# A change to a kernel

A Trainium2 kernel in raw Bass. Each change is traced through the code before it is run; then its result is given, and at the end why.

## The inputs

From the reference program:

~~~python
kernel_name = 'mk_vit_tower_postln_d1_tok_img1024_r4_4dbc27'
~~~

The reference program's inputs, by name, type and shape:

~~~text
x: float32 [8, 3, 256, 256]
L0_tok_scharr: float32 [2, 1, 3, 3]
L0_attn_Wq: float32 [256, 256]
L0_attn_bq: float32 [256]
L0_attn_Wk: float32 [256, 256]
L0_attn_bk: float32 [256]
L0_attn_Wv: float32 [256, 256]
L0_attn_bv: float32 [256]
L0_ffn_Wr: float32 [256, 8]
L0_ffn_W1: float32 [8, 256, 1024]
L0_ffn_W2: float32 [8, 1024, 256]
~~~

## The kernel

This version passes the check below. Parts that the changes do not touch are left out, as marked.

~~~python
from contextlib import ExitStack
import numpy as np
import concourse.bass as bass
from concourse import mybir
P = 128
ALU = mybir.AluOpType
ACT = mybir.ActivationFunctionType
AX_X = mybir.AxisListType.X
F32 = mybir.dt.float32
F32R = mybir.dt.float32r
BF16 = mybir.dt.bfloat16
U32 = mybir.dt.uint32
GRAY = (0.2989, 0.587, 0.114)
EPS = 1e-5
MASKED = -3.0e38
CAP_FACTOR = 1.25
NOWHERE = 1 << 20
def vit_tower_kernel(
    nc: bass.Bass,
    x: bass.AP,
    scharr: bass.AP,
    Wq: bass.AP,
# ... lines 23 to 31 left out
):
    B, CH, S, D = x.shape
    E, _, F = W1.shape
    DC, SC, FC = D // P, S // P, F // P
    T = B * S
    CAP = int(CAP_FACTOR * T / E)
    TAPS = 3
    GR = P // TAPS
    GO = GR - TAPS + 1
    GROUPS = -(-S // GO)
    HALF_GROUPS = (P + 1 - GR) // GO + 1
    PAD_ROWS = (GROUPS - 1) * GO + GR
    PAD_COLS = D + TAPS - 1
    ROW = D + 2
    SLOTS = [(i, min(P, CAP - i)) for i in range(0, CAP, P)]
    NS = len(SLOTS)
    LAST_TILES = ((0,), tuple(range(1, NS)))
    SCALE = float(D) ** -0.5
    assert D == 2 * P and S == 2 * P and CH == 3 and F % P == 0
    dispatched = nc.dram_tensor("dispatched", [E * CAP, ROW], F32, kind="Internal").ap()
    padded = nc.dram_tensor("padded", [B, PAD_ROWS, PAD_COLS], F32, kind="Internal").ap()
    out_rows = out.rearrange("b s d -> (b s) d")
    with ExitStack() as ctx:
        def sb(name, shape, dt=F32):
            return ctx.enter_context(nc.sbuf_tensor(name, shape, dt))
        def sem(name):
            return ctx.enter_context(nc.semaphore(name))
        bank = [ctx.enter_context(nc.psum_tensor(f"bank{i}", [P, 512], F32)) for i in range(8)]
        LOGITS, COUNTS, VALUES = 0, SC * E, P
# ... lines 61 to 65 left out
        TAP_COLS = 2 * TAPS * TAPS - (TAPS - 1)
# ... lines 67 to 79 left out
        bvb = sb("bvb", [P, D])
# ... lines 81 to 83 left out
        WCOLS = DC * F + FC * D
        PIECE = WCOLS // 4
# ... lines 86 to 88 left out
        VCOLS = D + 2
        attn_hi = w_hi[:, 1, :]
        attn_lo = w_lo[:, 1, :]
        def halves(start, *dims):
            n = int(np.prod(dims))
            names = "abc"[:len(dims)]
            cut = f"p ({' '.join(names)}) -> p {' '.join(names)}"
            sizes = dict(zip(names, dims))
            return [t[:, start:start + n].rearrange(cut, **sizes) for t in (attn_hi, attn_lo)]
# ... lines 98 to 102 left out
        PIX, SHIFTED, EIN = 2 * CH * SC * D, 2 * GROUPS * D, E * NS * ROW
# ... lines 104 to 133 left out
        TR = 3
# ... lines 135 to 166 left out
        bias_in = sem("bias_in")
        consts_in = sem("consts_in")
        attn_w_in = sem("attn_w_in")
        w_in = [sem(f"w_in{i}") for i in range(2)]
# ... lines 171 to 186 left out
        dve_step = sem("dve_step")
# ... lines 188 to 195 left out
        xnat_done = sem("xnat_done")
# ... lines 197 to 243 left out
        BLANKS = 4
        KB = E * CAP // P // BLANKS
        AHEAD_CONV, AHEAD_GRAY = 2, 4
        L = B - 1
        SPLIT_AT, SPLIT_EARLY = 4, 2
        def route_bank(b):
            return bank[4] if b < L - 1 else bank[b - (L - 1)]
        @block.sync
        def _(sp):
            def load_picture(b):
                if b >= 2:
                    sp.wait_ge(gray_ready, b - 1)
                sp.dma_start(pix[:, b % 2].rearrange("p c s d -> p (c s) d"),
                             x[b].rearrange("c (s p) d -> p (c s) d", p=P)).then_inc(pix_in[b % 2], 16)
            def store_gray(b):
                sp.wait_ge(gray_ready, b + 1)
                sp.dma_start(padded[b, 1:1 + S, :].rearrange("(s p) d -> p s d", p=P), gray[:, b % 2]
                             ).then_inc(gray_out[b % 2], 16)
            def load_groups(b, first, end, signal):
                for dx in range(TAPS):
                    src = bass.AP(padded.tensor, padded[b, first * GO, dx].offset,
                                  [[PAD_COLS, GR], [GO * PAD_COLS, end - first], [1, D]])
                    sp.dma_start(shifted[dx * GR:(dx + 1) * GR, b % 2, first:end], src).then_inc(signal, 16)
            def load_shifted(b):
                sp.wait_ge(gray_out[b % 2], 16 * (b // 2 + 1))
                if b >= 2:
                    sp.wait_ge(conv_done, DC * (b - 1))
                load_groups(b, 0, GROUPS, shifted_in[b % 2])
            def load_first(e):
                if e >= 2:
                    sp.wait_ge(w_lo_ready, 4 * (e - 1))
                sp.dma_start(w_raw[:, e % 2, 0:DC * F].rearrange("p (c f) -> p c f", c=DC),
                             W1[e].rearrange("(c p) f -> p c f", p=P)).then_inc(w_in[e % 2], 16)
            def load_second(e):
                sp.dma_start(w_raw[:, e % 2, DC * F:WCOLS].rearrange("p (c d) -> p c d", c=FC),
                             W2[e].rearrange("(c p) d -> p c d", p=P)).then_inc(w_in[e % 2], 16)
            def store_lone(b):
                sp.wait_ge(lone_ready, b + 1)
                sp.dma_start(out_rows[b * S:(b + 1) * S].rearrange("(s p) d -> p s d", p=P), lone[:, b % 2]
                             ).then_inc(lone_out[b % 2], 16)
            def fill_table(k):
                sp.dma_start(dispatched_w[:, k * KB:(k + 1) * KB, :],
                             blank[:, :].unsqueeze(1).broadcast_to([P, KB, ROW])).then_inc(blanked, 16)
            sp.dma_start(pix[:, 0, :, 0, :], x[0, :, 0:P, :].rearrange("c p d -> p c d")).then_inc(first_pix, 16)
            sp.dma_start(pix[:, 0, :, 1, :], x[0, :, P:S, :].rearrange("c p d -> p c d")).then_inc(pix_in[0], 16)
            for dx in range(TAPS):
                src = bass.AP(scharr.tensor, dx, [[0, GR], [1, TAP_COLS]])
                sp.dma_start(taps[dx * GR:(dx + 1) * GR], src).then_inc(taps_in, 16)
            sp.wait_ge(pool_const, 1)
            sp.dma_start(padded[:, 0, :], zeros[0:B, :]).then_inc(frame_out, 16)
            sp.dma_start(padded[:, 1 + S:PAD_ROWS, :].rearrange("b r c -> r b c"),
                         zeros[0:PAD_ROWS - 1 - S, :].unsqueeze(1).broadcast_to(
                             [PAD_ROWS - 1 - S, B, PAD_COLS])).then_inc(frame_out, 16)
            sp.dma_start(wv[:, :, :], Wv.rearrange("(c p) d -> p c d", p=P)).then_inc(attn_w_in, 16)
            sp.dma_start(wq[:, :, :], Wq.rearrange("(p c) d -> p c d", c=DC)).then_inc(attn_w_in, 16)
            sp.dma_start(wk[:, :, :], Wk.rearrange("(p c) d -> p c d", c=DC)).then_inc(attn_w_in, 16)
            sp.wait_ge(first_gray, 1)
            sp.dma_start(padded[0, 1:1 + P, :], gray[:, 0, 0]).then_inc(first_out, 16)
            sp.wait_ge(gray_ready, 1)
            sp.dma_start(padded[0, 1 + P:1 + S, :], gray[:, 0, 1]).then_inc(gray_out[0], 16)
            sp.dma_start(bqc[:, :], bq.rearrange("(p c) -> p c", c=DC)).then_inc(bias_in, 16)
            sp.dma_start(bkc[:, :], bk.rearrange("(p c) -> p c", c=DC)).then_inc(bias_in, 16)
            sp.wait_ge(frame_out, 32)
            sp.wait_ge(first_out, 16)
            load_groups(0, 0, HALF_GROUPS, first_shifted)
            sp.wait_ge(gray_out[0], 16)
            load_groups(0, HALF_GROUPS, GROUPS, shifted_in[0])
            load_picture(1)
            load_picture(2)
            sp.dma_start(bvb[:, :], bv.rearrange("(o d) -> o d", o=1).broadcast_to([P, D])).then_inc(consts_in, 16)
            sp.dma_start(wr[:, :, :], Wr.rearrange("(c p) e -> p c e", p=P)).then_inc(consts_in, 16)
            sp.wait_ge(pool_const, 2)
            for b in range(1, AHEAD_GRAY):
                store_gray(b)
                load_picture(b + 2)
                if b < AHEAD_CONV:
                    load_shifted(b)
            for i in range(B + 2):
                if i >= 0 and i + AHEAD_CONV < B:
                    load_shifted(i + AHEAD_CONV)
                if i < 2:
                    fill_table(2 * i)
                    fill_table(2 * i + 1)
                elif i < 6:
                    load_first((i - 2) // 2) if i % 2 == 0 else load_second((i - 2) // 2)
                if i >= 2:
                    store_lone(i - 2)
                if i + AHEAD_GRAY < B:
                    store_gray(i + AHEAD_GRAY)
                if i + AHEAD_GRAY + 2 < B:
                    load_picture(i + AHEAD_GRAY + 2)
            for i in range(TR):
                sp.wait_ge(rows_out[i], 16 * SC * len(range(i, B, TR)))
            full = CAP // P
            for e in range(E):
                sp.dma_start(ein[:, e, 0:full, :],
                             dispatched[e * CAP:e * CAP + full * P].rearrange("(j p) r -> p j r", p=P)
                             ).then_inc(ein_in[e], 16)
                sp.dma_start(ein[0:CAP - full * P, e, full, :],
                             dispatched[e * CAP + full * P:(e + 1) * CAP]).then_inc(ein_in[e], 16)
            for e in range(2, E):
                load_first(e)
                load_second(e)
            for i in range(2):
                sp.wait_ge(lone_out[i], 16 * (B // 2))
                sp.wait_ge(z_out[i], 16 * NS * (E // 2))
        @block.gpsimd
        def _(pool):
            steps = [0]
            def step(ins):
                steps[0] += 1
                ins.then_inc(pool_step, 1)
            def settle():
                pool.wait_ge(pool_step, steps[0])
            def link(ins):
                step(ins)
                settle()
            step(pool.memset(gray[:, :, :, 0:1], 0.0))
            step(pool.memset(gray[:, :, :, PAD_COLS - 1:PAD_COLS], 0.0))
            step(pool.memset(tap_mask[:, :, :], 0.0))
            pool.memset(zeros[:, :], 0.0).then_inc(pool_const, 1)
            settle()
            for dx in range(TAPS):
                link(pool.affine_select(out=tap_mask[0:TAPS * GR], in_=tap_mask[0:TAPS * GR],
                                        compare_op=ALU.not_equal, fill=1.0, base=-dx * GR,
                                        pattern=[[-1, TAPS], [-1, GO]], channel_multiplier=1))
            link(pool.memset(blank[:, :], 0.0))
            pool.memset(blank[:, D + 1:D + 2].bitcast(U32), NOWHERE).then_inc(pool_const, 1)
# ... lines 372 to 389 left out
            def tokens(b):
                pool.wait_ge(edges_ready, DC * (b + 1))
                if b >= 2:
                    pool.wait_ge(scores_done, b - 1)
                pool.tensor_tensor(xT[:, b % 2], edges_abs[:, :, 0, :], edges_abs[:, :, 1, :], ALU.add
                                   ).then_inc(xT_ready, 1)
            def tokens_low(b):
                pool.wait_ge(xT_hi_ready, b + 1)
                pool.tensor_tensor(xT_lo[:, b % 2], xT[:, b % 2], xT_hi[:, b % 2].bitcast(F32), ALU.subtract
                                   ).then_inc(xT_lo_ready, 1)
            def scale_rows(b):
                pool.wait_ge(var_ready, b + 1)
                if b >= 2:
                    pool.wait_ge(t_ready, SC * (b - 1))
                link(pool.tensor_tensor(rstd[:, b % 2], ve[:, :], minus_half[:, 0:SC], ALU.pow))
                pool.tensor_tensor(nmr[:, b % 2], nmean[:, :], rstd[:, b % 2], ALU.mult).then_inc(rstd_ready, 1)
            def number_rows(b):
                if b >= TR:
                    pool.wait_ge(rows_out[b % TR], 16 * SC * (b // TR))
                step(pool.tensor_copy(trow[:, b % TR, :, D + 1:D + 2].bitcast(U32),
                                      token_id[:, SC * b:SC * b + SC].unsqueeze(2)))
            def scale_lone(b):
                link(pool.tensor_tensor(v2[:, :], rstd[:, b % 2], rstd[:, b % 2], ALU.mult))
                link(pool.tensor_tensor(v2n[:, :], v2[:, :], mv[:, :, 1], ALU.mult))
                link(pool.tensor_scalar(v2e[:, :], v2n[:, :], 1.0, EPS / 4, ALU.mult, ALU.add))
                if b >= 2:
                    pool.wait_ge(lone_ready, b - 1)
                pool.tensor_tensor(lone_scale[:, b % 2], v2e[:, :], minus_half[:, 0:SC], ALU.pow
                                   ).then_inc(lone_scale_ready, 1)
            def exp_bias(b):
                pool.wait_ge(nmax_ready, SC * (b + 1))
                pool.wait_ge(rowc_ready, b + 1)
                if b >= 1:
                    pool.wait_ge(probs_ready, b)
                link(pool.tensor_tensor(nfull[:, :], nmax[:, :], rowc[:, :], ALU.subtract))
                pool.tensor_tensor(nbias[:, :], nfull[:, :], rowc[:, :], ALU.add).then_inc(nbias_ready, 1)
            def scatter(b):
                pool.wait_ge(slot_ready, b + 1)
                pool.wait_ge(factor_ready, b + 1)
                settle()
                if b == 0:
                    pool.wait_ge(blanked, 16 * BLANKS)
                for s in range(SC):
                    pool.indirect_dma_start(
                        dispatched, bass.IndirectOffsetOnAxis(ap=slot[:, b % TR, s:s + 1], axis=0),
                        trow[:, b % TR, s, :], None, bounds_check=E * CAP - 1, oob_is_err=False
                    ).then_inc(rows_out[b % TR], 16)
            def split_low(n):
                e, k = divmod(n, 4)
                c = slice(k * PIECE, (k + 1) * PIECE)
                pool.wait_ge(w_hi_ready, n + 1)
                pool.tensor_tensor(w_lo[:, e % 2, c], w_raw[:, e % 2, c], w_hi[:, e % 2, c].bitcast(F32),
                                   ALU.subtract).then_inc(w_lo_ready, 1)
# ... lines 443 to 501 left out
        def _(act):
            def scale_red(b):
                act.wait_ge(pix_in[b % 2], 16 * (b // 2 + 1))
                if b >= 2:
                    act.wait_ge(gray_ready, b - 1)
                act.activation(red[:, b % 2], pix[:, b % 2, 0], ACT.Copy, scale=GRAY[0]).then_inc(red_ready, 1)
            def edges(b):
                if b >= 1:
                    act.wait_ge(xT_ready, b)
                for c in range(DC):
                    act.wait_ge(conv_done, DC * b + c + 1)
                    act.activation(edges_abs[:, c].rearrange("p f s -> p (f s)"), bank[c][:, :], ACT.Abs
                                   ).then_inc(edges_ready, 1)
            def tokens_high(b):
                act.wait_ge(xT_ready, b + 1)
                if b >= 2:
                    act.wait_ge(scores_done, b - 1)
                act.activation(xT_hi[:, b % 2], xT[:, b % 2], ACT.Copy).then_inc(xT_hi_ready, 1)
            def project_keys(b):
                act.wait_ge(y_done, b + 1)
                if b >= 1:
                    act.wait_ge(scores_done, b)
                for c in range(DC):
                    ins = act.activation(yT_hi[:, c, :], bank[3][:, c * S:(c + 1) * S], ACT.Identity,
                                         bias=key_bias[:, c:c + 1])
                ins.then_inc(yT_hi_ready, 1)
            def project_values(b):
                act.wait_ge(v_done, b + 1)
                if b >= 2:
                    act.wait_ge(attn_done, b - 1)
                act.activation(val[:, b % 2, 0, :], bank[3][:, 0:D], ACT.Copy)
                act.activation(val[:, b % 2, 1, :], bank[4][:, VALUES:VALUES + D], ACT.Copy)
            def row_constant(b):
                if b >= 1:
                    act.wait_ge(nbias_ready, b)
                for s, (at, o) in enumerate(((3, D), (4, VALUES + D))):
                    ins = act.activation(rowc[:, s:s + 1], bank[at][:, o:o + 1], ACT.Identity,
                                         bias=bias_dot[:, 0:1], scale=SCALE)
                ins.then_inc(rowc_ready, 1)
            def probs(b):
                act.wait_ge(nbias_ready, b + 1)
                if b >= 1:
                    act.wait_ge(pT_done, b)
                for s in range(SC):
                    n = (s + 1) * P
                    ins = act.activation(prob[:, s, 0:n], score[:, s, 0:n], ACT.Exp, bias=nbias[:, s:s + 1],
                                         scale=-1.0, accum_out=psumr[:, b % 2, s:s + 1])
                ins.then_inc(probs_ready, 1)
            def prob_t(b):
                act.wait_ge(pT_done, b + 1)
                if b >= 1:
                    act.wait_ge(attn_done, b)
                act.activation(probT[:, :], bank[7][:, 0:S + P], ACT.Copy).then_inc(probT_ready, 1)
            def norm_rows(b):
                act.wait_ge(rstd_ready, b + 1)
                if b >= TR:
                    act.wait_ge(rows_out[b % TR], 16 * SC * (b // TR))
                    act.wait_ge(tT_done, b - TR + 1)
                for s in range(SC):
                    act.activation(trow[:, b % TR, s, 0:D], resid[:, b % 2, s, :], ACT.Identity,
                                   bias=nmr[:, b % 2, s:s + 1], scale=rstd[:, b % 2, s:s + 1]).then_inc(t_ready, 1)
            def norm_lone(b):
                act.wait_ge(lone_scale_ready, b + 1)
                act.wait_ge(t_ready, SC * (b + 1))
                if b >= 2:
                    act.wait_ge(lone_out[b % 2], 16 * (b // 2))
                for s in range(SC):
                    ins = act.activation(lone[:, b % 2, s, :], trow[:, b % TR, s, 0:D], ACT.Copy,
                                         scale=lone_scale[:, b % 2, s:s + 1])
                ins.then_inc(lone_ready, 1)
            def t_t(b):
                act.wait_ge(tT_done, b + 1)
                if b >= 1:
                    act.wait_ge(logits_done, b)
                act.activation(tT[:, :, :].rearrange("p c s -> p (c s)"), bank[2][:, :], ACT.Copy
                               ).then_inc(tT_ready, 1)
            def route_exp(b):
                act.wait_ge(lsub_ready, b + 1)
                act.activation(lexp[:, :, :], lsub[:, :, :], ACT.Exp).then_inc(lexp_ready, 1)
            def split_high(n):
                e, k = divmod(n, 4)
                c = slice(k * PIECE, (k + 1) * PIECE)
                act.wait_ge(w_in[e % 2], 32 * (e // 2 + 1))
                if e >= 2:
                    act.wait_ge(h_used, FC * (e - 1))
                act.activation(w_hi[:, e % 2, c], w_raw[:, e % 2, c], ACT.Copy).then_inc(w_hi_ready, 1)
            act.wait_ge(first_pix, 16)
            act.activation(red[:, 0, 0], pix[:, 0, 0, 0], ACT.Copy, scale=GRAY[0]).then_inc(first_red, 1)
            act.wait_ge(pix_in[0], 16)
            act.activation(red[:, 0, 1], pix[:, 0, 0, 1], ACT.Copy, scale=GRAY[0]).then_inc(red_ready, 1)
            act.wait_ge(setup_mm, 1)
            for c in range(DC):
                ins = act.activation(wvT_hi[:, c, 0:D], bank[2][:, c * D:(c + 1) * D], ACT.Copy)
            ins.then_inc(wv_hi_ready, 1)
            scale_red(1)
            edges(0)
            tokens_high(0)
            scale_red(2)
            scale_red(3)
            act.wait_ge(setup_ev, 2)
            for i in range(L):
                if i >= 2:
                    t_t(i - 2)
                if i >= 1:
                    prob_t(i - 1)
                project_keys(i)
                if i >= 1:
                    tokens_high(i + 1)
                if i >= 2:
                    norm_lone(i - 2)
                    route_exp(i - 2)
                if 0 <= i - SPLIT_AT < SPLIT_EARLY:
                    split_high(i - SPLIT_AT)
                if i >= 1 and i + AHEAD_GRAY < B:
                    scale_red(i + AHEAD_GRAY)
                project_values(i)
                row_constant(i)
                if i >= 1:
                    norm_rows(i - 1)
                if i == L - 1:
                    project_keys(L)
                probs(i)
                if i == 0:
                    edges(1)
                    scale_red(AHEAD_GRAY)
                    tokens_high(1)
                if i + AHEAD_CONV < B:
                    edges(i + AHEAD_CONV)
            t_t(L - 2)
            project_values(L)
            row_constant(L)
            prob_t(L - 1)
            probs(L)
            prob_t(L)
            norm_lone(L - 2)
            norm_rows(L - 1)
            t_t(L - 1)
            route_exp(L - 2)
            norm_rows(L)
            route_exp(L - 1)
            t_t(L)
            norm_lone(L - 1)
            route_exp(L)
            norm_lone(L)
            for n in range(SPLIT_EARLY, 4):
                split_high(n)
            def ein_t(e):
                if e >= 2:
                    act.wait_ge(h_done, FC * (e - 1))
                for c, b in enumerate((3, 7)):
                    act.wait_ge(einT_done, DC * e + c + 1)
                    act.activation(einT_hi[:, e % 2, c, :], bank[b][:, 0:CAP], ACT.Copy).then_inc(einT_hi_ready, 1)
            def hidden(e, j):
                n = FC * e + j
                act.wait_ge(h_done, n + 1)
                if n >= 3:
                    act.wait_ge(h_used, n - 2)
                act.activation(h_hi[:, n % 3, :], bank[n % 3][:, 0:CAP], ACT.Relu).then_inc(h_hi_ready, 1)
            def norm_out(e):
                act.wait_ge(yrstd_ready, e + 1)
                if e >= 2:
                    act.wait_ge(z_out[e % 2], 16 * NS * (e // 2))
                for j, (_, n) in enumerate(SLOTS):
                    ins = act.activation(z[0:n, e % 2, j, :], y[0:n, e % 2, j, :], ACT.Identity,
                                         bias=ynmr[0:n, e % 2, j:j + 1], scale=yrstd[0:n, e % 2, j:j + 1])
                ins.then_inc(z_ready, 1)
            ein_t(0)
            for e in range(E):
                for j in range(FC):
                    hidden(e, j)
                    if e >= 2 and j == 1:
                        norm_out(e - 2)
                    if e >= 1 and j == 0:
                        split_high(4 * e + 3)
                    if e == E - 1 and j == 6:
                        norm_out(e - 1)
                    if e + 1 < E:
                        if j in (3, 4, 7):
                            split_high(4 * (e + 1) + (3, 4, 7).index(j))
                        if j == 5:
                            ein_t(e + 1)
            e = E - 1
            act.wait_ge(z_out[e % 2], 16 * NS * (e // 2))
            for i, tiles in enumerate(LAST_TILES):
                act.wait_ge(yrstd_ready, E + i)
                for j in tiles:
                    n = SLOTS[j][1]
                    act.activation(z[0:n, e % 2, j, :], y[0:n, e % 2, j, :], ACT.Identity,
                                   bias=ynmr[0:n, e % 2, j:j + 1], scale=yrstd[0:n, e % 2, j:j + 1]
                                   ).then_inc(z_ready, 1)
        @block.vector
        def _(dve):
            steps = [0]
            def step(ins):
                steps[0] += 1
                ins.then_inc(dve_step, 1)
            def settle():
                dve.wait_ge(dve_step, steps[0])
            def link(ins):
                step(ins)
                settle()
            def make_gray(b):
                dve.wait_ge(red_ready, b + 1)
                if b == 2:
                    dve.wait_ge(first_out, 16)
                if b >= 2:
                    dve.wait_ge(gray_out[b % 2], 16 * (b // 2))
                link(dve.scalar_tensor_tensor(red[:, b % 2], pix[:, b % 2, 1], GRAY[1], red[:, b % 2],
                                              ALU.mult, ALU.add))
                dve.scalar_tensor_tensor(gray[:, b % 2, :, 1:D + 1], pix[:, b % 2, 2], GRAY[2], red[:, b % 2],
                                         ALU.mult, ALU.add).then_inc(gray_ready, 1)
            K = TAPS * GR
            dve.wait_ge(pool_const, 1)
            for s, (scaled, made) in enumerate(((first_red, first_gray), (red_ready, gray_ready))):
                dve.wait_ge(scaled, 1)
                link(dve.scalar_tensor_tensor(red[:, 0, s], pix[:, 0, 1, s], GRAY[1], red[:, 0, s],
                                              ALU.mult, ALU.add))
                dve.scalar_tensor_tensor(gray[:, 0, s, 1:D + 1], pix[:, 0, 2, s], GRAY[2], red[:, 0, s],
                                         ALU.mult, ALU.add).then_inc(made, 1)
            dve.wait_ge(taps_in, 16 * TAPS)
            dve.wait_ge(pool_const, 2)
            link(dve.tensor_scalar(half_taps[0:K], taps[0:K], 0.5, None, ALU.mult))
            for dy in range(TAPS):
                for f in range(2):
                    tap = (f * TAPS + dy) * TAPS
                    w = half_taps[0:K, tap:tap + 1]
                    if dy == 0:
                        ins = dve.tensor_scalar(band[0:K, f, :], tap_mask[0:K, dy, :], w, None, ALU.mult)
                    else:
                        ins = dve.scalar_tensor_tensor(band[0:K, f, :], tap_mask[0:K, dy, :], w,
                                                       band[0:K, f, :], ALU.mult, ALU.add)
                    if dy < TAPS - 1:
                        step(ins)
                    else:
                        ins.then_inc(band_ready, 1)
                settle()
            def residual_in(b, s):
                if s == 0:
                    dve.wait_ge(xnat_done, b + 1)
                ins = dve.tensor_tensor(xb[:, b % 2, s, :], bank[2][:, s * D:(s + 1) * D], bvb[:, :], ALU.add)
                step(ins) if s < SC - 1 else ins.then_inc(xb_ready, 1)
            def keys_low(b):
                dve.wait_ge(yT_hi_ready, b + 1)
                for c in range(DC):
                    ins = dve.scalar_tensor_tensor(yT_lo[:, c, :], bank[3][:, c * S:(c + 1) * S],
                                                   key_bias[:, c:c + 1], yT_hi[:, c, :].bitcast(F32),
                                                   ALU.add, ALU.subtract)
                    if c < DC - 1:
                        step(ins)
                ins.then_inc(yT_ready, 1)
            def softmax_max(b):
                dve.wait_ge(scores_done, b + 1)
                if b >= 1:
                    dve.wait_ge(probs_ready, b)
                for s in range(SC):
                    n = (s + 1) * P
                    dve.tensor_tensor_reduce(score[:, s, 0:n], bank[6][:, s * S:s * S + n],
                                             causal[:, S - n:S], -SCALE, -MASKED, ALU.add, ALU.min,
                                             nmax[:, s:s + 1]).then_inc(nmax_ready, 1)
            def softmax_sum(b):
                dve.wait_ge(probs_ready, b + 1)
                step(dve.reciprocal(rinv[:, b % 2, :], psumr[:, b % 2, :]))
            def attend(b):
                dve.wait_ge(attn_done, b + 1)
                settle()
                dve.wait_ge(xb_ready, b + 1)
                if b >= 2:
                    dve.wait_ge(t_ready, SC * (b - 1))
                for s in range(SC):
                    dve.scalar_tensor_tensor(resid[:, b % 2, s, :], bank[5][:, s * D:(s + 1) * D],
                                             rinv[:, b % 2, s:s + 1], xb[:, b % 2, s, :], ALU.mult, ALU.add
                                             ).then_inc(resid_ready, 1)
                for s in range(SC):
                    dve.wait_ge(resid_ready, SC * b + s + 1)
                    step(dve.bn_stats(stats[:, s, :], resid[:, b % 2, s, :]))
                if b >= 1:
                    dve.wait_ge(lone_scale_ready, b)
                settle()
                for s in range(SC):
                    step(dve.bn_aggr(mv[:, s, :], stats[:, s, :]))
                settle()
                step(dve.tensor_scalar(nmean[:, :], mv[:, :, 0], -1.0, None, ALU.mult))
                dve.tensor_scalar(ve[:, :], mv[:, :, 1], EPS, None, ALU.add).then_inc(var_ready, 1)
            def route(b):
                dve.wait_ge(logits_done, b + 1)
                logits = route_bank(b)[:, LOGITS:LOGITS + SC * E].rearrange("p (s e) -> p s e", e=E)
                link(dve.tensor_reduce(lmax[:, :], logits, AX_X, ALU.max))
                peak = lmax[:, :].unsqueeze(2).broadcast_to([P, SC, E])
                step(dve.tensor_tensor(hit[:, :, :], logits, peak, ALU.is_equal))
                dve.tensor_tensor(lsub[:, :, :], logits, peak, ALU.subtract).then_inc(lsub_ready, 1)
                settle()
                link(dve.tensor_tensor(hrank[:, :, :], hit[:, :, :], rank[:, :, :], ALU.mult))
                link(dve.tensor_reduce(best[:, b % 2], hrank[:, :, :], AX_X, ALU.max))
                link(dve.tensor_tensor(onehot[:, b % 2], rank[:, :, :],
                                       best[:, b % 2].unsqueeze(2).broadcast_to([P, SC, E]), ALU.is_equal))
                link(dve.tensor_tensor(onehots[:, b + 1, :], onehots[:, b, :], onehot[:, b % 2, 0, :], ALU.add))
                dve.tensor_tensor(onehots[:, b + 1, :], onehots[:, b + 1, :], onehot[:, b % 2, 1, :], ALU.add
                                  ).then_inc(onehot_ready, 1)
                dve.wait_ge(onehot_ready, b + 1)
            def factor(b):
                dve.wait_ge(lexp_ready, b + 1)
                link(dve.tensor_reduce(lsum[:, :], lexp[:, :, :], AX_X, ALU.add))
                dve.reciprocal(trow[:, b % TR, :, D], lsum[:, :]).then_inc(factor_ready, 1)
            def assign(b):
                dve.wait_ge(count_done, b + 1)
                count = route_bank(b)[:, COUNTS:COUNTS + SC * E].rearrange("p (s e) -> p s e", e=E)
                step(dve.tensor_tensor(mine[:, :, :], onehot[:, b % 2], count, ALU.mult))
                step(dve.tensor_scalar(base[:, :], best[:, b % 2], -float(CAP), float(E * CAP - 1),
                                       ALU.mult, ALU.add))
                settle()
                link(dve.tensor_reduce(place[:, :], mine[:, :, :], AX_X, ALU.add))
                step(dve.tensor_scalar(over[:, :], place[:, :], float(CAP), float(NOWHERE), ALU.is_gt, ALU.mult))
                step(dve.tensor_tensor(basep[:, :], base[:, :], place[:, :], ALU.add))
                settle()
                if b >= TR:
                    dve.wait_ge(rows_out[b % TR], 16 * SC * (b // TR))
                dve.tensor_tensor(slot[:, b % TR, :], basep[:, :], over[:, :], ALU.add).then_inc(slot_ready, 1)
            dve.wait_ge(setup_mm, 2)
            link(dve.tensor_copy(wqk_hi.rearrange("p a b -> p (a b)"), bank[3][:, :]))
            dve.tensor_tensor(wqk_lo.rearrange("p a b -> p (a b)"), bank[3][:, :],
                              wqk_hi.bitcast(F32).rearrange("p a b -> p (a b)"), ALU.subtract
                              ).then_inc(setup_ev, 1)
            dve.wait_ge(wv_hi_ready, 1)
            for c in range(DC):
                step(dve.tensor_tensor(wvT_lo[:, c, 0:D], bank[2][:, c * D:(c + 1) * D],
                                       wvT_hi[:, c, 0:D].bitcast(F32), ALU.subtract))
            make_gray(1)
            dve.wait_ge(edges_ready, DC)
            dve.tensor_tensor(xT[:, 0], edges_abs[:, :, 0, :], edges_abs[:, :, 1, :], ALU.add
                              ).then_inc(xT_ready, 1)
            dve.wait_ge(xT_hi_ready, 1)
            dve.tensor_tensor(xT_lo[:, 0], xT[:, 0], xT_hi[:, 0].bitcast(F32), ALU.subtract
                              ).then_inc(xT_lo_ready, 1)
            dve.wait_ge(setup_mm, 3)
            biases = bank[4][:, DC:2 * DC].unsqueeze(2).broadcast_to([P, DC, VCOLS - D])
            step(dve.tensor_copy(wvT_hi[:, :, D:VCOLS], biases))
            step(dve.tensor_copy(key_bias[:, :], bank[4][:, 0:DC]))
            step(dve.tensor_scalar(bias_dot[:, :], bank[4][:, 2 * DC:2 * DC + 1], SCALE, None, ALU.mult))
            settle()
            dve.tensor_tensor(wvT_lo[:, :, D:VCOLS], biases, wvT_hi[:, :, D:VCOLS].bitcast(F32),
                              ALU.subtract).then_inc(setup_ev, 1)
            make_gray(2)
            make_gray(3)
            dve.wait_ge(pool_const, 4)
            for i in range(L):
                keys_low(i)
                if i >= 2:
                    route(i - 2)
                if i >= 1:
                    attend(i - 1)
                if i >= 2:
                    factor(i - 2)
                residual_in(i, 0)
                residual_in(i, 1)
                softmax_max(i)
                if i == L - 1:
                    keys_low(L)
                if i >= 2:
                    assign(i - 2)
                if i == 0:
                    softmax_sum(i)
                if i + AHEAD_GRAY < B:
                    make_gray(i + AHEAD_GRAY)
                if i >= 1:
                    softmax_sum(i)
            softmax_max(L)
            residual_in(L, 0)
            residual_in(L, 1)
            attend(L - 1)
            softmax_sum(L)
            attend(L)
            route(L - 2)
            factor(L - 2)
            route(L - 1)
            assign(L - 2)
            factor(L - 1)
            assign(L - 1)
            route(L)
            factor(L)
            assign(L)
            def split_low(n):
                e, k = divmod(n, 4)
                c = slice(k * PIECE, (k + 1) * PIECE)
                dve.wait_ge(w_hi_ready, n + 1)
                dve.tensor_tensor(w_lo[:, e % 2, c], w_raw[:, e % 2, c], w_hi[:, e % 2, c].bitcast(F32),
                                  ALU.subtract).then_inc(w_lo_ready, 1)
            def ein_t(e):
                for c, b in enumerate((3, 7)):
                    dve.wait_ge(einT_hi_ready, DC * e + c + 1)
                    ins = dve.tensor_tensor(einT_lo[:, e % 2, c, :], bank[b][:, 0:CAP],
                                            einT_hi[:, e % 2, c, :].bitcast(F32), ALU.subtract)
                    ins.then_inc(einT_ready, 1)
            def hidden(e, j):
                n = FC * e + j
                dve.wait_ge(h_hi_ready, n + 1)
                dve.scalar_tensor_tensor(h_lo[:, n % 3, :], bank[n % 3][:, 0:CAP], 0.0,
                                         h_hi[:, n % 3, :].bitcast(F32), ALU.max, ALU.subtract
                                         ).then_inc(h_ready, 1)
            def expert_out(e):
                if e >= 2:
                    dve.wait_ge(z_ready, e - 1)
                for j, (_, n) in enumerate(SLOTS):
                    if j < NS - 1:
                        dve.wait_ge(tile_done, (NS - 1) * e + j + 1)
                    else:
                        dve.wait_ge(h_used, FC * (e + 1))
                    dve.scalar_tensor_tensor(y[0:n, e % 2, j, :], bank[4 + j][0:n, 0:D],
                                             ein[0:n, e, j, D:D + 1], ein[0:n, e, j, 0:D],
                                             ALU.mult, ALU.add).then_inc(y_ready, 1)
            def expert_stats(e):
                for j, (_, n) in enumerate(SLOTS):
                    dve.wait_ge(y_ready, NS * e + j + 1)
                    step(dve.bn_stats(ystats[0:n, j, :], y[0:n, e % 2, j, :]))
            def expert_var(e):
                if e >= 1:
                    dve.wait_ge(yrstd_ready, e)
                settle()
                for j, (_, n) in enumerate(SLOTS):
                    step(dve.bn_aggr(ymv[0:n, j, :], ystats[0:n, j, :]))
                settle()
                step(dve.tensor_scalar(ynmean[:, :], ymv[:, :, 0], -1.0, None, ALU.mult))
                settle()
                dve.tensor_scalar(yve[:, :], ymv[:, :, 1], EPS, None, ALU.add).then_inc(yvar_ready, 1)
# ... lines 925 to 966 left out
        def _(pe):
            def product(to, a, b, first, last):
                (ah, al), (bh, bl) = a, b
                pe.matmul(to, ah, bh, start=first, stop=False)
                pe.matmul(to, ah, bl, start=False, stop=False)
                return pe.matmul(to, al, bh, start=False, stop=last)
# ... lines 973 to 999 left out
            def convolve_groups(b, c, first, end):
                K = TAPS * GR
                acc = bank[c][:, :].rearrange("p (f s) -> p f s", f=2)
                for g in range(first, end):
                    n = min(GO, S - g * GO)
                    ins = pe.matmul(acc[:, :, g * GO:g * GO + n], shifted[0:K, b % 2, g, c * P:(c + 1) * P],
                                    band[0:K, :, 0:n], start=True, stop=True)
                return ins
            def convolve(b):
                pe.wait_ge(shifted_in[b % 2], 16 * TAPS * (b // 2 + 1))
                for c in range(DC):
                    if b >= 1:
                        pe.wait_ge(edges_ready, DC * (b - 1) + c + 1)
                    convolve_groups(b, c, 0, GROUPS).then_inc(conv_done, 1)
            def project_keys(b):
                pe.wait_ge(xT_lo_ready, b + 1)
                if b >= 1:
                    pe.wait_ge(rowc_ready, b)
                for c in range(DC):
                    for k in range(DC):
                        w = slice(c * P, (c + 1) * P)
                        ins = product(bank[3][:, c * S:(c + 1) * S], (wqk_hi[:, k, w], wqk_lo[:, k, w]),
                                      (xT_hi[:, b % 2, k, :], xT_lo[:, b % 2, k, :]), k == 0, k == DC - 1)
                ins.then_inc(y_done, 1)
            def tokens_as_rows(b):
                if b >= 2:
                    pe.wait_ge(tT_ready, b - 1)
                for s in range(SC):
                    for c in range(DC):
                        ins = pe.transpose(bank[2][:, s * D + c * P:s * D + (c + 1) * P],
                                           xT[:, b % 2, c, s * P:(s + 1) * P], ident[:, :])
                ins.then_inc(xnat_done, 1)
            def project_values(b):
                pe.wait_ge(yT_ready, b + 1)
                for s, (at, o) in enumerate(((3, 0), (4, VALUES))):
                    if s == 1 and 2 <= b < L:
                        pe.wait_ge(lsub_ready, b - 1)
                    if b == 0:
                        pe.wait_ge(setup_ev, 2)
                    if s == 1 and b == L:
                        pe.wait_ge(slot_ready, b - 2)
                    t = slice(s * P, (s + 1) * P)
                    for k in range(DC):
                        ins = product(bank[at][:, o:o + VCOLS], (xT_hi[:, b % 2, k, t], xT_lo[:, b % 2, k, t]),
                                      (wvT_hi[:, k, :], wvT_lo[:, k, :]), k == 0, k == DC - 1)
                ins.then_inc(v_done, 1)
            def scores(b):
                if b >= 1:
                    pe.wait_ge(nmax_ready, SC * b)
                for s in range(SC):
                    n = (s + 1) * P
                    for k in range(DC):
                        q = slice(s * P, (s + 1) * P)
                        ins = product(bank[6][:, s * S:s * S + n], (yT_hi[:, k, q], yT_lo[:, k, q]),
                                      (xT_hi[:, b % 2, k, 0:n], xT_lo[:, b % 2, k, 0:n]), k == 0, k == DC - 1)
                ins.then_inc(scores_done, 1)
            def prob_t(b):
                pe.wait_ge(probs_ready, b + 1)
                pe.transpose(bank[7][:, 0:P], prob[:, 0, 0:P], ident[:, :])
                pe.transpose(bank[7][:, P:2 * P], prob[:, 1, 0:P], ident[:, :])
                pe.transpose(bank[7][:, 2 * P:3 * P], prob[:, 1, P:2 * P], ident[:, :]).then_inc(pT_done, 1)
            def attend(b):
                pe.wait_ge(probT_ready, b + 1)
                if b >= 1:
                    pe.wait_ge(resid_ready, SC * b)
                pe.matmul(bank[5][:, 0:D], probT[:, 0:P], val[:, b % 2, 0, :], start=True, stop=True)
                pe.matmul(bank[5][:, D:2 * D], probT[:, P:2 * P], val[:, b % 2, 0, :], start=True, stop=False)
                pe.matmul(bank[5][:, D:2 * D], probT[:, 2 * P:3 * P], val[:, b % 2, 1, :], start=False, stop=True
                          ).then_inc(attn_done, 1)
            def turn(b):
                pe.wait_ge(t_ready, SC * (b + 1))
                pe.wait_ge(xb_ready, min(b + 2, B))
                for c in range(DC):
                    for s in range(SC):
                        ins = pe.transpose(bank[2][:, c * S + s * P:c * S + (s + 1) * P],
                                           trow[:, b % TR, s, c * P:(c + 1) * P], ident[:, :])
                ins.then_inc(tT_done, 1)
            def logits(b):
                pe.wait_ge(tT_ready, b + 1)
                if b >= L - 1:
                    pe.wait_ge(edges_ready, DC * B)
                else:
                    if b >= 1:
                        pe.wait_ge(slot_ready, b)
                    pe.wait_ge(rowc_ready, b + 2 if b < L - 2 else B)
                for s in range(SC):
                    for k in range(DC):
                        o = LOGITS + s * E
                        ins = pe.matmul(route_bank(b)[:, o:o + E], tT[:, k, s * P:(s + 1) * P], wr[:, k, :],
                                        start=(k == 0), stop=(k == DC - 1))
                ins.then_inc(logits_done, 1)
            def count(b):
                pe.wait_ge(onehot_ready, b + 1)
                if b < L - 1:
                    pe.wait_ge(rowc_ready, min(b + 3, B))
                o, acc = COUNTS, route_bank(b)
                pe.matmul(acc[:, o:o + E], ones[:, :], onehots[:, b, :], start=True, stop=False)
                pe.matmul(acc[:, o:o + E], tri[:, :], onehot[:, b % 2, 0, :], start=False, stop=True)
                pe.matmul(acc[:, o + E:o + 2 * E], ones[:, :], onehots[:, b, :], start=True, stop=False)
                pe.matmul(acc[:, o + E:o + 2 * E], ones[:, :], onehot[:, b % 2, 0, :], start=False, stop=False)
                pe.matmul(acc[:, o + E:o + 2 * E], tri[:, :], onehot[:, b % 2, 1, :], start=False, stop=True
                          ).then_inc(count_done, 1)
            setup()
            pe.wait_ge(band_ready, 2)
            pe.wait_ge(first_shifted, 16 * TAPS)
            for c in range(DC):
                convolve_groups(0, c, 0, HALF_GROUPS)
            pe.wait_ge(shifted_in[0], 16 * TAPS)
            for c in range(DC):
                convolve_groups(0, c, HALF_GROUPS, GROUPS).then_inc(conv_done, 1)
            setup_biases()
            pe.wait_ge(setup_ev, 1)
            project_keys(0)
            for i in range(L):
                if i >= 1:
                    prob_t(i - 1)
                if 1 <= i:
                    project_keys(i)
                tokens_as_rows(i)
                if i >= 2:
                    logits(i - 2)
                if i >= 1:
                    attend(i - 1)
                project_values(i)
                scores(i)
                if i >= 2:
                    count(i - 2)
                if i == 0:
                    convolve(1)
                if i + AHEAD_CONV < B:
                    convolve(i + AHEAD_CONV)
                if i == L - 1:
                    project_keys(L)
                if i >= 1:
                    turn(i - 1)
            project_values(L)
            scores(L)
            prob_t(L - 1)
            tokens_as_rows(L)
# ... lines 1139 to 1149 left out
            def ein_t(e):
                pe.wait_ge(ein_in[e], 32)
                if e >= 1:
                    pe.wait_ge(einT_ready, DC * e)
                for c, b in enumerate((3, 7)):
                    for j, (o, n) in enumerate(SLOTS):
                        ins = pe.transpose(bank[b][:, o:o + n], ein[0:n, e, j, c * P:(c + 1) * P],
                                           ident[0:n, 0:n])
                    ins.then_inc(einT_done, 1)
# ... lines 1159 to 1171 left out
            def expert_out(e, j):
# ... lines 1173 to 1177 left out
                for i, (o, m) in enumerate(SLOTS):
                    if j == 0 and e >= 1:
                        pe.wait_ge(y_ready, NS * (e - 1) + i + 1)
                    ins = product(bank[4 + i][0:m, 0:D], (h_hi[:, n % 3, o:o + m], h_lo[:, n % 3, o:o + m]),
                                  (w_hi[:, e % 2, w], w_lo[:, e % 2, w]), j == 0, j == FC - 1)
                    if j == FC - 1 and i < NS - 1:
                        ins.then_inc(tile_done, 1)
                ins.then_inc(h_used, 1)
            ein_t(0)
            for e in range(E):
                for j in range(FC):
                    hidden(e, j)
                    if j == 5 and e + 1 < E:
                        ein_t(e + 1)
                    n = FC * e + j - 2
# ... lines 1193 to 1203 left out
_INS = ['x', 'L0_tok_scharr', 'L0_attn_Wq', 'L0_attn_bq', 'L0_attn_Wk', 'L0_attn_bk', 'L0_attn_Wv', 'L0_attn_bv',
        'L0_ffn_Wr', 'L0_ffn_W1', 'L0_ffn_W2']
_OUTS = [((8, 256, 256), 'float32')]
def kernel(**inputs):
# ... lines 1208 to 1213 left out
    for name in _INS:
        a = _np.ascontiguousarray(inputs[name])
        arrays[f"in_{name}_dram"] = a
        args.append(nc.dram_tensor(f"in_{name}_dram", a.shape, _mybir.dt.from_np(a.dtype), kind="ExternalInput").ap())
    for i, (shape, dtype) in enumerate(_OUTS):
        dt = _mybir.dt.from_np(_np.dtype(dtype))
        args.append(nc.dram_tensor(f"out_{i}_dram", shape, dt, kind="ExternalOutput").ap())
# ... lines 1221 to 1225 left out
~~~

## The check

Each version is built for the chip and then run in the instruction-level simulator with its race detector on. The run must end, and the outputs must be finite and agree with the reference within bounds. A version can fail by a data race, a semaphore race, a deadlock, NaN or inf, wrong values, a read of memory that it has not written, or a refusal by the build. The simulator fills memory that was never written with NaN and refuses most reads of bytes that still belong to an earlier tile.

## Change 1, to the kernel above

~~~diff
--- before.py
+++ after.py
@@ -303,12 +303,12 @@
             sp.dma_start(padded[0, 1 + P:1 + S, :], gray[:, 0, 1]).then_inc(gray_out[0], 16)
             sp.dma_start(bqc[:, :], bq.rearrange("(p c) -> p c", c=DC)).then_inc(bias_in, 16)
             sp.dma_start(bkc[:, :], bk.rearrange("(p c) -> p c", c=DC)).then_inc(bias_in, 16)
+            load_picture(1)
             sp.wait_ge(frame_out, 32)
             sp.wait_ge(first_out, 16)
             load_groups(0, 0, HALF_GROUPS, first_shifted)
             sp.wait_ge(gray_out[0], 16)
             load_groups(0, HALF_GROUPS, GROUPS, shifted_in[0])
-            load_picture(1)
             load_picture(2)
             sp.dma_start(bvb[:, :], bv.rearrange("(o d) -> o d", o=1).broadcast_to([P, D])).then_inc(consts_in, 16)
             sp.dma_start(wr[:, :, :], Wr.rearrange("(c p) e -> p c e", p=P)).then_inc(consts_in, 16)
@@ -597,7 +597,6 @@
             edges(0)
             tokens_high(0)
             scale_red(2)
-            scale_red(3)
             act.wait_ge(setup_ev, 2)
             for i in range(L):
                 if i >= 2:
@@ -612,7 +611,9 @@
                     route_exp(i - 2)
                 if 0 <= i - SPLIT_AT < SPLIT_EARLY:
                     split_high(i - SPLIT_AT)
-                if i >= 1 and i + AHEAD_GRAY < B:
+                if i == 0:
+                    scale_red(AHEAD_GRAY - 1)
+                elif i + AHEAD_GRAY < B:
                     scale_red(i + AHEAD_GRAY)
                 project_values(i)
                 row_constant(i)
@@ -841,7 +842,6 @@
             dve.tensor_tensor(wvT_lo[:, :, D:VCOLS], biases, wvT_hi[:, :, D:VCOLS].bitcast(F32),
                               ALU.subtract).then_inc(setup_ev, 1)
             make_gray(2)
-            make_gray(3)
             dve.wait_ge(pool_const, 4)
             for i in range(L):
                 keys_low(i)
@@ -853,6 +853,8 @@
                     factor(i - 2)
                 residual_in(i, 0)
                 residual_in(i, 1)
+                if i == 0:
+                    make_gray(AHEAD_GRAY - 1)
                 softmax_max(i)
                 if i == L - 1:
                     keys_low(L)
~~~

### Trace

1. The diff, in order.
- Sync: `load_picture(1)` moves ahead of the `frame_out` and `first_out` waits; it touches `pix[:, 1]` and `pix_in[1]`.
- ACT, before the loop: `scale_red(3)` goes (`red[:, 1]`, `pix[:, 1]`, `red_ready`).
- ACT, in the loop: i=0 runs `scale_red(3)` between `project_keys(0)` and `project_values(0)`; an `elif` covers the rest.
- DVE, before the loop: `make_gray(3)` goes (`red[:, 1]`, `gray[:, 1]`, `gray_ready`, `dve_step`).
- DVE, in the loop: i=0 runs `make_gray(3)` after the two `residual_in(0, ...)`, before `softmax_max(0)`.

2. Constants: B=8, L=7, DC=2, SC=2, AHEAD_GRAY=4, AHEAD_CONV=2.

3. Does the early `load_picture(1)` overwrite anything? With b=1 there is no wait. The earlier picture loads fill `pix[:, 0]` only. The next writer of `pix[:, 1]` is `load_picture(3)`, behind `gray_ready` >= 2, which `make_gray(1)` raises. The arena lines around `PIX, SHIFTED, EIN` are left out; the skipped waits are on the frame stores and the first gray stores. The printed lines put none of their sources (`zeros`, `gray[:, 0]`) in `pix[:, 1]`. The placement itself cannot be read.

4. `pix_in[1]`: can two loads share it in flight? Load 1 raises it to 16. Load 3 needs `gray_ready` 2, hence `make_gray(1)`, hence `red_ready` 2, hence `scale_red(1)`, which waited for `pix_in[1]` >= 16. The full count shows that the data landed, as the Trainium skill's DMA page states. `scale_red(3)` waits for 16*(3//2+1)=32. No mixing occurs.

5. ACT sequence. Before the loop: 0 in two halves, then 1, 2. Loop i=0: 3, and after `probs(0)` and `edges(1)`, 4. At i=1, 2, 3: 5, 6, 7. At i=4, 8<8 is false. `red_ready` therefore follows 1 to 8, each picture once. DVE: 0, 1, 2 before the loop; i=0 gives 3 then 4; i=1..3 give 5, 6, 7. The orders agree.

6. Can `scale_red(3)` block `project_values(0)` for ever? It needs `gray_ready` >= 2 (`make_gray(1)`, in setup) and `pix_in[1]` >= 32. Sync issues load 3 after `store_gray(1)`, both behind `gray_ready` 2. Nothing from loop i=0 is required.

7. Can `make_gray(3)` block? DVE first passes `keys_low(0)`, needing `yT_hi_ready` 1 from ACT's `project_keys(0)`, which is ahead of `scale_red(3)`. It then passes `residual_in`, needing `xnat_done` 1 from PE's `tokens_as_rows(0)`; that follows `project_keys(0)` and needs no later gray. `make_gray(3)` waits for `red_ready` 4 and `gray_out[1]` >= 16. `store_gray(1)` supplies the latter.

8. Sync now holds longer at `store_gray(3)`, `gray_ready` >= 4. Is something behind it needed to reach `make_gray(3)`? Ahead of it are the consts loads, `store_gray(1)`, load 3, `load_shifted(1)`, `store_gray(2)` and load 4. Behind it are load 5 and `load_shifted(2)`. PE's `convolve(1)` uses the former side. `convolve(2)` uses `load_shifted(2)`, but PE reaches it after `scores(0)` and needs `edges(1)` too. Since `make_gray(3)` precedes `softmax_max(0)` and needs only step 7, no cycle closes. `edges(1)` follows `probs(0)`, whose pool input comes from `nmax_ready` 2 and `rowc_ready` 1; both follow freely.

9. Picture 4: `scale_red(4)` needs `pix_in[0]` >= 48 (the second-half load, then loads 2 and 4) and `gray_ready` >= 3, raised by `make_gray(2)`. `make_gray(4)` needs `gray_out[0]` >= 32, from the second-half store and `store_gray(2)`. Both exist.

10. Buffer reuse: `scale_red(3)` writes `red[:, 1]` behind `gray_ready` 2, so `make_gray(1)` has finished reading it. `make_gray(3)` writes `gray[:, 1]` behind `store_gray(1)` complete. Its two scalar_tensor_tensor instructions have `link` between them, which also waits for the outstanding `residual_in(0, 0)` step.

11. Did the removed calls order something else? ACT's lost wait, `gray_ready` 2, is followed by `setup_ev` >= 2, which DVE raises later than `make_gray(1)`. DVE's lost waits were `red_ready` 4 and `gray_out[1]` 16. `residual_in` reads `bvb`; does it now lack a wait? The old picture-3 waits never implied `consts_in`, because DMA completion is not FIFO per issuing engine. The actual `consts_in` wait is not printed; it may stand before `pool_const` 4. The settle of DVE's setup steps remains explicit before `setup_ev` and again in `make_gray(2)`.

12. PSUM: the moved instructions touch SBUF only, and bank 2, 3 and 6 ordering rests on unchanged waits.

13. Weighing: no fault was found. The riskiest new access is the unguarded early write to `pix[:, 1]`, which is its first use, with `scale_red(1)` behind `pix_in[1]` >= 16. The residual doubt is the unprinted arena placement. The forecast is a pass.

Verdict before the run: it passes the check (chance of passing: 94 in 100).

### Result

The version failed with a data race.

~~~text
RaceCondition: Single-core race (core 0)
READ(bvb) without proper synchronization with prior op WRITE(bvb) that updates consts_in to 16, but this READ only waited on consts_in >= 0. The prior op is SDMA packets on HWDGE queue of SP (qSPDynamicHW) engines 0,1,2,3,4,5,6,7,8,9,10,11,12,13,14,15 (#22 on engine 0).
Prior Instruction I-81 :  SP DMACopy out=[dt.float32@bvb_set:[[256, 128], [1, 256]]] in=[dt.float32@in_L0_attn_bv_dram_set:[[0, 128], [1, 256]]] queue=qSPDynamicHW mode=Copy oob_is_err=True cce_op=AluOpType.bypass single_packet=False ant_dge_precooked=True  update:S[consts_in]+=16
Current Instruction I-1394 : DVE TensorTensor wait:S[xnat_done]>=1 out=[dt.float32@tokens_mem_set+1024:[[3072, 128], [1, 256]]] in=[dt.float32@bank2_set:[[512, 128], [1, 256]], dt.float32@bvb_set:[[256, 128], [1, 256]]] op=AluOpType.add  update:S[dve_step]++1
~~~

## Trying a fix

The message reports that DVE's `residual_in(0, 0)` reads `bvb` while counting nothing of `consts_in`, which the `bvb` load raises to 16. Before the change, `make_gray(3)` stood ahead of the loop and waited for `gray_out[1]` >= 16. SP issues `store_gray(1)` after the `bvb` load, on the same queue and 16 engines, so its strongly ordered increments implied that `bvb` had landed. Moving `make_gray(3)` below both `residual_in` calls removed that cover. `make_gray(2)` cannot replace it: picture 2's load precedes `bvb`. Step 11 wrongly dismissed this order. The repair needs an explicit DVE wait. The printed `bvb` and `wr` loads share `consts_in`, so 32 is their full count. Placed before the loop, it covers both calls and keeps `make_gray(3)` where the change put it.

~~~diff
--- before.py
+++ after.py
@@ -844,4 +844,5 @@
             make_gray(2)
             dve.wait_ge(pool_const, 4)
+            dve.wait_ge(consts_in, 32)
             for i in range(L):
                 keys_low(i)
~~~

The full count of 32 orders both constant loads before DVE enters the loop, so the reported read is covered. SP reaches those loads after `gray_ready` 1 and the first picture's transfers, none of which needs the loop, so no deadlock should arise. Remaining risks are an unprinted extra increment of `consts_in`, and an arena overlap hidden by the first error. Every printed input has its load in view, which makes the former unlikely; a pass is expected. Chance of passing: 88 in 100.

The patched version passed the check.

The run confirms that the explicit `consts_in` count closes the reported read and that nothing deadlocks; the patched version was not run on a chip. It cures the fault: DVE now waits for the `bvb` load itself. Standing before the loop, the wait also holds `keys_low(0)`, which reads neither constant. `scale_red(3)`, `make_gray(3)` and the early `load_picture(1)` stay where the change put them.

## Why change 1 failed

The rule is that a read of what a Sync DMA wrote must be ordered after that DMA's full completion count, directly, through an engine that waited for it, or through the full count of a later DMA on the same queue that uses every engine the first one used. It comes from the Trainium skill's DMA page, on strongly ordered increments. `red_ready` >= 4, through `pix_in[1]` >= 32, was a second carrier before the change. A chip could read stale data too, because nothing orders the read; whether it would lose the race was not run.

The trace in hindsight. Step 11 asked the right question and closed it wrongly. Its warning that completion is not FIFO concerns a later DMA on fewer engines; with all 16 on both sides, the full count does carry the order. It also leaned on a `consts_in` wait that "may stand before `pool_const` 4".

The printed code showed enough. `bvb` is loaded before `store_gray(1)`, `residual_in` names no `consts_in`, and after the move every printed DVE wait ahead of `residual_in(0, 0)` on a Sync DMA, direct or through another engine, goes back to one issued before `bvb`. Following `gray_out[1]` back to Sync's issue order would have exposed the loss.

Step 11 also listed ACT's lost wait as `gray_ready` 2 alone; ACT lost `pix_in[1]` >= 32 as well. Step 13's "no fault was found" and its choice of riskiest access fall with this. The counts in steps 4, 5 and 9 hold.

To carry over. When a call containing waits moves later past other accesses on its engine, list the buffers which those accesses share with DMAs or other engines and check whether the moved waits were their only cover. For data that a DMA wrote, such cover includes a full count from a later DMA on the same queue that uses at least the same SDMA engines, since the increments are strongly ordered.
